# A change to a kernel

A Trainium2 kernel in raw Bass. Each change is traced through the code before it is run; then its result is given, and at the end why.

## The inputs

From the reference program:

~~~python
kernel_name = 'mk_prb_d1_jaxref_r4_9ba0bd'
~~~

The reference program's inputs, by name, type and shape:

~~~text
L0_attn_hidden_states: float32 [1, 2048, 512]
L0_attn_Wq: float32 [512, 384]
L0_attn_Wk: float32 [512, 384]
L0_attn_Wv: float32 [512, 768]
L0_attn_Wa: float32 [512, 6]
L0_attn_Wb: float32 [512, 6]
L0_attn_Wg: float32 [512, 768]
L0_attn_Wo: float32 [768, 512]
L0_attn_conv_wq: float32 [384, 4]
L0_attn_conv_wk: float32 [384, 4]
L0_attn_conv_wv: float32 [768, 4]
L0_attn_A_log: float32 [6]
L0_attn_dt_bias: float32 [6]
L0_attn_norm_weight: float32 [128]
L0_ffn_gate_cp: float32 [8134]
L0_ffn_up_cp: float32 [8134]
L0_ffn_down_cp: float32 [8134]
~~~

## The kernel

This version passes the check below. Parts that the changes do not touch are left out, as marked.

~~~python
import concourse.bass as bass
from concourse import mybir
from contextlib import ExitStack
import numpy as np
F32 = mybir.dt.float32
F16 = mybir.dt.float16
BF16 = mybir.dt.bfloat16
U8 = mybir.dt.uint8
ALU = mybir.AluOpType
ACT = mybir.ActivationFunctionType
T_ALL, D = 2048, 512
HB = D // 128
# ... lines 13 to 15 left out
NCH = ST // CH
NH, DK, DV = 6, 64, 128
NPAIR = NH // 2
KD, VD = NH * DK, NH * DV
TAPS = 4
NQK = 2 * KD // 128
NV = VD // 128
NBLK = NQK + NV
# ... lines 24 to 40 left out
    i = np.clip(np.floor(t).astype(np.int64), 0, NCP - 2)
    first = i.reshape(NCOL, 128)[:, 0]
    knot = (i.reshape(NCOL, 128) == first[:, None]).sum(axis=1)
    frac = (t.reshape(NCOL, 128)[:, 0] - first).astype(np.float32).reshape(128, NCR)
    step = (NCP - 1.0) / (n - 1)
    powers = np.stack([(np.arange(128) * step) ** k for k in range(4)])
    hi = powers.astype(np.float16)
    lo = (powers - hi).astype(np.float16)
    shift = np.arange(NCOL) - first
    cuts = [0] + [int(c) for c in np.nonzero(np.diff(shift))[0] + 1] + [NCOL]
    runs = [(a, b, int(first[a])) for a, b in zip(cuts[:-1], cuts[1:])]
    rows = np.arange(128, dtype=np.float32).reshape(128, 1)
    return runs, frac, knot.astype(np.float32), rows, np.concatenate([hi, lo, hi]).astype(np.float32)
class At:
    def __init__(self, reg, off):
        self.reg, self.off = reg, off
    def val(self, per, n):
        assert self.first() or self.off * per + n > 0
        return self.off * per + n if self.reg is None else self.reg * per + (self.off * per + n)
    def idx(self):
        return self.off if self.reg is None else self.reg + self.off
    def first(self):
        return self.reg is None and self.off == 0
class Steps:
    def __init__(self, per):
        self.per, self.n = per, 0
    def start(self, at):
        assert self.n in (0, self.per), (self.n, self.per)
        self.at, self.n = at, 0
    def next(self):
        self.n += 1
        return self.at.val(self.per, self.n)
def bank_uses():
# ... lines 74 to 82 stand in the diff
        order += [(2, ("D", c, 0)), (3, ("D", c, 1))] + [(4 + p, ("KQ", c, p)) for p in range(len(KQ_HEADS))]
    order += [(2, ("qsums",))]
    for k in range(NCH + 3):
        if k < NCH:
            order += [(2, ("X", k, 0)), (3, ("X", k, 1))]
        if 0 <= k - 1 < NCH:
            order += [(4, ("Y", k - 1)), (5, ("Z", k - 1, 0)), (6, ("Z", k - 1, 1))]
        if 0 <= k - 2 < NCH:
            order += [(7, ("X2", k - 2))]
        if 0 <= k - 3 < NCH:
            order += [(4, ("Z2", k - 3))]
    for c in range(NCH + 2):
        if c < NCH:
            order += [(2, ("KS", c, 0)), (3, ("KS", c, 1))]
        if c >= 2:
            order += [(7, ("WO", c - 2))]
        if c < NCH:
            order += [(4, ("U", c, 0)), (5, ("U", c, 1)), (6, ("QS", c, 0)), (7, ("QS", c, 1))]
        if 1 <= c <= NCH:
            order += [(5, ("OT", c - 1, 0)), (6, ("OT", c - 1, 1))]
        if c < NCH:
            order += [(4, ("dS", c)), (2, ("AU", c, 0)), (3, ("AU", c, 1))]
    per, table = [0] * 8, {}
    for bank, u in order:
        table[u] = (bank, per[bank])
        per[bank] += 1
    return table, per
class Preparation:
    def __init__(self, nc, A, scr, P, sb, sem, stage, spline, split):
        self.nc, self.A, self.scr, self.P = nc, A, scr, P
        self.stage = stage
        self.ab_stage = sb("ab_stage", [128, HB, 2 * NH])
        self.nw, self.nw_s = sb("nw", [128, 1]), sb("nw_s", [128, 1])
# ... lines 116 to 137 left out
        P = self.P
# ... lines 139 to 161 left out
    def load_small(self, sp):
        A, P, small_in = self.A, self.P, self.small_in
# ... lines 164 to 168 left out
        sp.dma_start(P.taps[:, NQK:NBLK, :], A.cwv.rearrange("(b p) t -> p b t", p=128)).then_inc(small_in, 16)
# ... lines 170 to 210 left out
        P = self.P
# ... lines 212 to 267 left out
    def constants(self, pool):
        P, const_made = self.P, self.const_made
# ... lines 270 to 290 left out
        made(g.memset(P.phalf[:], 0.5))
# ... lines 292 to 295 left out
def attend(nc, A, scr, P, nst=NST):
    uses, per = bank_uses()
    with ExitStack() as ctx:
# ... lines 299 to 302 left out
        NCHH = NCH * NH
# ... lines 304 to 308 left out
        kq = sb("kq", [128, NPAIR, 2, ST])
# ... lines 310 to 313 left out
        BA = sb("BA", [128, 2, NCHH, CH])
        eg = sb("eg", [128, 2, NH, CH])
        Tbd = sb("Tbd", [128, NCHH, CH])
        W = sb("W", [128, NCHH, CH])
# ... lines 318 to 333 left out
        sums = sb("sums", [128, 4 * NCHH])
        rk2, cj, eq, nk, gam, ngam, suf, ks = (sb(n, [128, NCHH]) for n in
                                               ("rk2", "cj", "eq", "nk", "gam", "ngam", "suf", "ks"))
# ... lines 337 to 343 left out
        sq = BA[:, 1, :, :].rearrange("p (n a) c -> p n (a c)", n=NQK)
# ... lines 345 to 351 left out
        ab_ready, ab_exp, ab_ln, g_ready = sem("ab_ready"), sem("ab_exp"), sem("ab_ln"), sem("g_ready")
        dve_step, t32_step = sem("dve_step"), sem("t32_step")
        halo_used, raw_ready, cv_ready, silu_done, sq_ready = (
            sem("halo_used"), sem("raw_ready"), sem("cv_ready"), sem("silu_done"), sem("sq_ready"))
        dec_ready, nk_ready, ks_ready = sem("dec_ready"), sem("nk_ready"), sem("ks_ready")
        gm_ready, a_masked = sem("gm_ready"), sem("a_masked")
        taps_ready, tap_step, v_conv = sem("taps_ready"), sem("tap_step"), sem("v_conv")
# ... lines 359 to 363 left out
        prep = Preparation(nc, A, scr, P, sb, sem,
                           [BA[:, 0, NCHH // 2 * i:NCHH // 2 * (i + 1), :].rearrange("p i c -> p (i c)") for i in range(2)]
# ... lines 366 to 376 left out
        def ready(eng, u, s):
            b, n = uses[u]
            eng.wait_ge(done[b], s.val(per[b], n + 1))
# ... lines 380 to 384 left out
        def _(pe):
# ... lines 386 to 403 left out
            def decay_products(s):
                ps, f = claim(("ab",), s)
                for t in (NCH - 2, NCH - 1):
                    ready(pe, ("ln", t), s)
# ... lines 408 to 411 left out
                                            hb == 0, hb == HB - 1)
                ins.then_inc(f, 1)
            def gate_products(s, c, h):
                ps, f = claim(("gate", c, h), s)
                col = 2 * KD + VD + 384 * h
                for hb in range(HB):
                    ins = split_product(ps[:, 0:384], P.w_hi[:, hb, col:col + 384], P.w_lo[:, hb, col:col + 384],
                                        x_hi[:, hb, CH * c:CH * c + CH], x_lo[:, hb, CH * c:CH * c + CH], True,
                                        hb == 0, hb == HB - 1)
                ins.then_inc(f, 1)
            def block_products(s, n):
                ps, f = claim(("blk", n), s)
                for hb in range(HB):
                    ins = split_product(ps[:], P.w_hi[:, hb, 128 * n:128 * n + 128], P.w_lo[:, hb, 128 * n:128 * n + 128],
                                        x_hi[:, hb, :], x_lo[:, hb, :], False, hb == 0, hb == HB - 1)
                ins.then_inc(f, 1)
            def norms(ps, col, s, which):
                for n in range(NPAIR * which, NPAIR * which + NPAIR):
                    pe.wait_ge(sq_ready, s.val(NQK, n + 1))
                    for c in range(NCH):
                        at = col + NH * c + 2 * (n % NPAIR)
                        ins = nc.tensor.matmul(ps[:, at:at + 2], square_of(n)[:, CH * c:CH * c + CH], P.pair[:], start=True, stop=True)
                return ins
            def token_sums(s):
                ps, f = claim(("sums",), s)
                pe.wait_ge(g_ready, s.val(1, 1))
                gv = g[:].rearrange("p c h -> p (c h)")
                for i, mask in enumerate((P.upto, P.after, P.ones)):
                    nc.tensor.matmul(ps[:, NCHH * i:NCHH * (i + 1)], mask[:], gv, start=True, stop=True)
                norms(ps, 3 * NCHH, s, 0).then_inc(f, 1)
            def query_sums(s):
                ps, f = claim(("qsums",), s)
# ... lines 444 to 450 stand in the diff
            def chunk_scores(s, c):
                pe.wait_ge(gm_ready, s.val(NCH, c + 1))
# ... lines 453 to 458 stand in the diff
                        rows = slice(DK * (h % 2), DK * (h % 2) + DK)
                        ins = nc.tensor.matmul(ps[:, 256 * k:256 * k + 256], kq[rows, h // 2, 0, CH * c:CH * c + CH],
                                               kq[rows, h // 2, :, CH * c:CH * c + CH], start=True, stop=True)
                    ins.then_inc(f, 1)
            def v_transposes(s, n):
                ps, f = claim(("vtr", n), s)
                pe.wait_ge(silu_done, s.val(NBLK, NQK + n + 1))
                for c in range(NCH):
                    ins = nc.tensor.transpose(ps[:, 128 * c:128 * c + 128], vT[:, n % 3, CH * c:CH * c + CH], P.ident[:])
                ins.then_inc(f, 1)
# ... lines 469 to 474 stand in the diff
                            for h in range(3):
                                i = ch(k, 2 * h + hf)
                                ins = nc.tensor.matmul(ps[:, 128 * h:128 * h + 128], BA[:, 0, i, :], Tbd[:, i, :], start=True, stop=True)
                            ins.then_inc(f, 1)
                    c = k - 1
                    if 0 <= c < NCH:
                        if c == 0:
                            pe.wait_ge(w_in, s.val(16 * NSUB, 16 * NSUB))
                        ps, f = claim(("Y", c), s)
                        for hf in range(2):
                            ready(pe, ("X", c, hf), s)
                        for h in range(NH):
                            ins = nc.tensor.matmul(ps[0:64, 64 * h:64 * h + 64], W[:, ch(c, h), 0:64],
                                                   eg[:, c % 2, h, 0:64], start=True, stop=True)
                        ins.then_inc(f, 1)
                        for hf in range(2):
                            ps, f = claim(("Z", c, hf), s)
                            for h in range(3):
                                i = 2 * h + hf
                                ins = nc.tensor.matmul(ps[:, 128 * h:128 * h + 128], eg[:, c % 2, i, :], W[:, ch(c, i), :], start=True, stop=True)
                            ins.then_inc(f, 1)
                    c = k - 2
                    if 0 <= c < NCH:
                        ps, f = claim(("X2", c), s)
                        ready(pe, ("Y", c), s)
                        for h in range(NH):
                            ins = nc.tensor.matmul(ps[:, 64 * h:64 * h + 64], BA[0:64, 0, ch(c, h), :],
                                                   T1[:, c % 2, h, :], start=True, stop=True)
                        ins.then_inc(f, 1)
                    c = k - 3
                    if 0 <= c < NCH:
                        ps, f = claim(("Z2", c), s)
                        ready(pe, ("X2", c), s)
                        for hf in range(2):
                            ready(pe, ("Z", c, hf), s)
# ... lines 510 to 520 left out
            def recur(s, c):
                if c >= 1:
                    ready(pe, ("dS", c - 1), s)
# ... lines 524 to 527 left out
                ready(pe, ("Z2", c), s)
                for hf in range(2):
                    ps, f = claim(("U", c, hf), s)
                    ready(pe, ("KS", c, hf), s)
# ... lines 532 to 539 left out
                for hf in range(2):
                    ready(pe, ("U", c, hf), s)
                for h in range(NH):
                    r = DK * (h % 2)
                    ins = nc.tensor.matmul(ps[r:r + DK, 128 * (h // 2):128 * (h // 2) + 128], ktok[:, c, DK * h:DK * h + DK],
                                           U[:, h, :], start=True, stop=True)
                ins.then_inc(f, 1)
                pe.wait_ge(a_masked, s.val(NCH, c + 1))
                for hf in range(2):
                    ps, f = claim(("AU", c, hf), s)
                    for h in range(hf, NH, 2):
                        ins = nc.tensor.matmul(ps[:, 128 * (h // 2):128 * (h // 2) + 128], BA[:, 1, ch(c, h), :], U[:, h, :], start=True, stop=True)
                    ins.then_inc(f, 1)
            def transpose_out(s, c):
                pe.wait_ge(og_ready, s.val(NCH, c + 1))
                for hf in range(2):
                    ps, f = claim(("OT", c, hf), s)
                    for h in range(3):
                        ins = nc.tensor.transpose(ps[:, 128 * h:128 * h + 128], O[:, c % 2, 2 * h + hf, :], P.ident[:])
                    ins.then_inc(f, 1)
            def project_out(s, c):
                ps, f = claim(("WO", c), s)
                for hf in range(2):
                    ready(pe, ("OT", c, hf), s)
                for h in range(NH):
                    ins = split_product(ps[:], P.wo_hi[:, h, :], P.wo_lo[:, h, :], og_hi[:, h, :], og_lo[:, h, :], True,
                                        h == 0, h == NH - 1)
                ins.then_inc(f, 1)
            def outputs_end(s, between):
                project_out(s, NCH - 2)
                between(0)
                transpose_out(s, NCH - 1)
                between(1)
                project_out(s, NCH - 1)
            def local(s, blocks):
                for n in blocks:
# ... lines 576 to 598 stand in the diff
            pe.wait_ge(prep.const_made, CONSTANTS)
            ln_transposes(s0, range(NCH))
            pe.wait_ge(prep.lo_done, 3)
            decay_products(s0)
            local(s0, range(NQK))
            pe.wait_ge(prep.lo_done, 9)
            with pe.Fori(0, nst - 1) as r:
                s, b = At(r, 1), At(r, 0)
                for c in range(NCH):
                    recur(b, c)
                    if c == 1:
                        ln_transposes(s, range(0, NCH // 2))
                    if c == 2:
                        ln_transposes(s, range(NCH // 2, NCH))
                decay_products(s)
                outputs_end(b, lambda n: block_products(s, n))
                local(s, range(2, NQK))
            b = At(None, nst - 1)
            for c in range(NCH):
                recur(b, c)
            outputs_end(b, lambda n: None)
        @block.vector
        def _(dve):
            steps = Steps(DVE_STEPS)
            t32 = Steps(T32_STEPS)
            v = nc.vector
            def ln_moments(s):
                dve.wait_ge(x_in, s.val(16, 16))
                for t in range(NCH):
                    v.bn_stats(stats[:, t, :], xb[:, t, :]).then_inc(ln_step, 1)
                dve.wait_ge(ln_step, s.val(LN_STEPS, NCH))
                def link_ln(ins, n):
                    ins.then_inc(ln_step, 1)
# ... lines 632 to 656 left out
            def decays(s):
                filled(dve, ("ab",), s)
                ps, d = out_of(("ab",))
                v.tensor_copy(ab[:].rearrange("p c n -> p (c n)"), ps[:, 0:2 * NCHH]).then_inc(d, 1)
                ready(dve, ("ab",), s)
# ... lines 662 to 665 left out
            def decays_end(s):
# ... lines 667 to 671 left out
                v.tensor_tensor(g[:], z[:], P.nega[:].unsqueeze(1).broadcast_to([128, NCH, NH]), ALU.mult).then_inc(g_ready, 1)
            def convolve(s, blocks):
                for i in range(TAPS):
                    for n in blocks:
                        if i == 0:
                            dve.wait_ge(raw_ready, s.val(NBLK, n + 1))
                            if not (s.first() and n < 2):
                                dve.wait_ge(silu_done, s.val(NBLK, n - 1))
# ... lines 680 to 693 left out
            def token_scales(s):
                filled(dve, ("sums",), s)
                ps, d = out_of(("sums",))
                v.tensor_copy(sums[:], ps[:, 0:4 * NCHH]).then_inc(d, 1)
                ready(dve, ("sums",), s)
                link(v.reciprocal(rk2[:], sums[:, 3 * NCHH:4 * NCHH]))
# ... lines 700 to 704 left out
            def query_scales(s):
# ... lines 706 to 708 left out
                v.tensor_scalar(eq[:], ps[:, 0:NCHH], DK * EPS / W_SCALE ** 2, None, ALU.mult).then_inc(d, 1)
            def k_tokens(s, c):
                filled(dve, ("ktr", c), s)
                ps, d = out_of(("ktr", c))
                v.tensor_tensor(ktok[:, c, :].rearrange("p (h k) -> p h k", h=NH), ps[:, 0:KD].rearrange("p (h k) -> p h k", h=NH),
                                ks[:, NH * c:NH * c + NH].unsqueeze(2).broadcast_to([128, NH, DK]), ALU.mult).then_inc(d, 1)
            def scores(s, c):
                for hf in range(2):
                    ready(dve, ("D", c, hf), s)
                for p, heads in enumerate(KQ_HEADS):
                    u = ("KQ", c, p)
                    filled(dve, u, s)
                    ps, d = out_of(u)
                    for k, h in enumerate(heads):
                        ins = v.scalar_tensor_tensor(out=BA[:, :, ch(c, h), :],
                                                     in0=ps[:, 256 * k:256 * k + 256].rearrange("p (k c) -> p k c", k=2),
                                                     scalar=cj[:, ch(c, h):ch(c, h) + 1],
                                                     in1=E[:, h, :].unsqueeze(1).broadcast_to([128, 2, CH]),
                                                     op0=ALU.mult, op1=ALU.mult)
                    ins.then_inc(d, 1)
            def invert_blocks(s):
                t32.start(s)
                def chain(ins):
                    n = t32.next()
                    ins.then_inc(t32_step, 1)
                    dve.wait_ge(t32_step, n)
                if not s.first():
                    dve.wait_ge(t_out, s.val(16, 0))
                    dve.wait_ge(tt_out, s.val(16, 0))
                chain(v.memset(tin[:], 0.0))
                chain(v.memset(tin[:, 0:SUB * SUB:SUB + 1], 1.0))
                dve.wait_ge(b_in, s.val(16, 16))
                tv = tin[:].rearrange("p (i c) -> p i c", i=SUB)
                for j in range(SUB - 1):
                    n, m = SUB - 1 - j, j + 1
                    prod = tmp[:, 0:n * m].rearrange("p (i c) -> p i c", i=n)
                    chain(v.tensor_tensor(prod, bin_[:, SUB * j + j + 1:SUB * j + SUB].unsqueeze(2).broadcast_to([NINST, n, m]),
                                          tv[:, j, 0:m].unsqueeze(1).broadcast_to([NINST, n, m]), ALU.mult))
                    chain(v.tensor_tensor(tv[:, j + 1:SUB, 0:m], tv[:, j + 1:SUB, 0:m], prod, ALU.subtract))
                chain(v.tensor_copy(bin_[:].rearrange("p (c i) -> p c i", c=SUB), tin[:].rearrange("p (i c) -> p c i", i=SUB)))
            def heads3(ps):
                return ps[:, 0:HALF].rearrange("p (h d) -> p h d", h=3)
# ... lines 751 to 756 stand in the diff
                            filled(dve, ("X", k, hf), s)
                            ps, d = out_of(("X", k, hf))
                            v.tensor_tensor(eg[:, k % 2, hf:NH:2, :], heads3(ps),
                                            P.level32[:].unsqueeze(1).broadcast_to([128, 3, CH]), ALU.mult).then_inc(d, 1)
                    c = k - 1
                    if 0 <= c < NCH:
                        filled(dve, ("Y", c), s)
                        ps, d = out_of(("Y", c))
                        v.tensor_tensor(T1[:, c % 2, :, :], Tbd[0:64, NH * c:NH * c + NH, 0:64], heads64(ps, 0),
                                        ALU.subtract).then_inc(d, 1)
                        for hf in range(2):
                            filled(dve, ("Z", c, hf), s)
                            ps, d = out_of(("Z", c, hf))
                            ws = W[:, NH * c + hf:NH * c + NH:2, :]
                            v.tensor_tensor(ws, ws, heads3(ps), ALU.subtract).then_inc(d, 1)
                    c = k - 3
                    if 0 <= c < NCH:
                        filled(dve, ("Z2", c), s)
                        ps, d = out_of(("Z2", c))
                        for hf in range(2):
                            ready(dve, ("Z", c, hf), s)
                        w = W[0:64, NH * c:NH * c + NH, 64:128]
                        v.tensor_tensor(w, w, heads64(ps, 0), ALU.subtract).then_inc(d, 1)
            def right_sides(s, c):
                for hf in range(2):
                    u = ("KS", c, hf)
                    filled(dve, u, s)
                    ps, d = out_of(u)
                    for h in range(hf, NH, 2):
                        ins = v.scalar_tensor_tensor(out=Rr[:, h, :], in0=ps[:, 128 * (h // 2):128 * (h // 2) + 128],
                                                     scalar=ngam[:, ch(c, h):ch(c, h) + 1], in1=V[:, c, h, :],
                                                     op0=ALU.mult, op1=ALU.add)
# ... lines 789 to 797 left out
            def outputs(s, c):
                for hf in range(2):
                    ready(dve, ("QS", c, hf), s)
                    u = ("AU", c, hf)
                    filled(dve, u, s)
                    ps, d = out_of(u)
                    o = O[:, c % 2, hf:NH:2, :]
                    v.tensor_tensor(o, heads3(ps), o, ALU.add).then_inc(d, 1)
            def mean_squares(s, c):
                dve.wait_ge(ss_ready, s.val(NCH, c + 1))
                v.scalar_tensor_tensor(out=t6[:, c % 2, :], in0=ss[:, c % 2, :], scalar=1.0 / (DV * W_SCALE ** 2),
                                       in1=eq[:, NH * c:NH * c + NH], op0=ALU.mult, op1=ALU.add).then_inc(t6_ready, 1)
            def gated(s, c):
                dve.wait_ge(rn_ready, s.val(NCH, c + 1))
                for h in range(NH):
                    o = O[:, c % 2, h, :]
                    ins = v.scalar_tensor_tensor(out=o, in0=o, scalar=rn[:, c % 2, h:h + 1],
                                                 in1=gate[:, c, DV * h:DV * h + DV], op0=ALU.mult, op1=ALU.mult)
                ins.then_inc(og_ready, 1)
            def og_part(s, c):
                for hf in range(2):
                    dve.wait_ge(oghi_ready, s.val(2 * NCH, 2 * c + hf + 1))
                    ps, d = out_of(("OT", c, hf))
                    hs = slice(hf, NH, 2)
                    v.tensor_tensor(og_lo[:, hs, :], heads3(ps), og_hi[:, hs, :], ALU.subtract).then_inc(d, 1)
            def residual(s, c):
                u = ("WO", c)
                filled(dve, u, s)
                ps, d = out_of(u)
                dve.wait_ge(xr_in[c % 2], s.val(16 * NCH // 2, 16 * (c // 2 + 1)))
                v.scalar_tensor_tensor(out=xr[:, c % 2, :], in0=ps[:], scalar=W_SCALE ** -2, in1=xr[:, c % 2, :],
                                       op0=ALU.mult, op1=ALU.add).then_inc(d, 1)
            def local(s, first):
                for n in range(first, NQK, 2):
# ... lines 832 to 840 stand in the diff
                invert_blocks(s)
                solve(s)
            def recur(b, c, following=None):
                right_sides(b, c)
                if following is not None:
                    ln_moments(following)
                if c >= 1:
                    mean_squares(b, c - 1)
                if c >= 2:
                    residual(b, c - 2)
                if c >= 1:
                    gated(b, c - 1)
                state(b, c)
                if following is not None:
                    ln_apply(following)
                if c >= 1:
                    og_part(b, c - 1)
                outputs(b, c)
            def outputs_end(b):
                mean_squares(b, NCH - 1)
                gated(b, NCH - 1)
                residual(b, NCH - 2)
                og_part(b, NCH - 1)
            s0 = At(None, 0)
            steps.start(s0)
            ln_moments(s0)
            ln_apply(s0)
            for i in range(2):
                prep.piece_low(dve, i)
            prep.decay_weights_low(dve)
            xn_parts(s0, range(NCH))
            prep.piece_low(dve, 2)
            prep.piece_low(dve, 3)
# ... lines 874 to 883 left out
            local(s0, NQK)
# ... lines 885 to 905 left out
        def _(act):
# ... lines 907 to 921 left out
            def gates(s, c, h):
                if not s.first():
                    act.wait_ge(og_ready, s.val(NCH, 0))
                u = ("gate", c, h)
                filled(act, u, s)
                ps, d = out_of(u)
                sc.activation(gate[:, c, 384 * h:384 * h + 384], ps[:, 0:384], ACT.Silu, scale=1.0 / W_SCALE).then_inc(d, 1)
            def raw_out(s, n):
                u = ("blk", n)
                filled(act, u, s)
                ps, d = out_of(u)
                if not (s.first() and n < 3):
                    act.wait_ge(raw_ready, s.val(NBLK, n - 2))
                    if 3 <= n < NQK + 3:
                        act.wait_ge(cv_ready, s.val(NQK, n - 2))
                    else:
                        act.wait_ge(v_conv, s.val(NV, (n - 2 if n < 3 else n - NQK - 2)))
                sc.activation(raw[:, n % 3, TAPS - 1:], ps[:], ACT.Copy, scale=1.0 / W_SCALE).then_inc(d, 1)
            def v_taps(s, n):
                i = n - NQK
                act.wait_ge(raw_ready, s.val(NBLK, n + 1))
                act.wait_ge(silu_done, s.val(NBLK, n - 1))
                if i >= 2:
                    act.wait_ge(v_conv, s.val(NV, i - 1))
                else:
                    filled(act, ("D", NCH - 1, 1), s)
                    ready(act, ("KQ", NCH - 1, len(KQ_HEADS) - 1), s)
# ... lines 949 to 954 left out
            def v_tokens(s, n):
                u = ("vtr", n)
                filled(act, u, s)
                ps, d = out_of(u)
                if n == 0:
                    act.wait_ge(nk_ready, s.val(1, 1))
                for c in range(NCH):
                    ins = sc.activation(V[:, c, n, :], ps[:, 128 * c:128 * c + 128], ACT.Copy, scale=nk[:, ch(c, n):ch(c, n) + 1])
                ins.then_inc(d, 1)
            def silu(s, n):
                if n < NQK:
                    act.wait_ge(cv_ready, s.val(NQK, n + 1))
                    dst = kq[:, n % NPAIR, n // NPAIR, :]
                else:
                    act.wait_ge(v_conv, s.val(NV, n - NQK + 1))
                    dst = vT[:, n % 3, :]
                    if n - NQK >= 3:
                        filled(act, ("vtr", n - NQK - 3), s)
                sc.activation(dst, cv[:, n % 2, :], ACT.Silu).then_inc(silu_done, 1)
            def decay_exps(s):
                ready(act, ("sums",), s)
                tot = sums[:, 2 * NCHH:3 * NCHH].rearrange("p (c b r) -> p c b r", c=NCH, r=2)
                sc.activation(gam[:], sums[:, 0:NCHH], ACT.Exp).then_inc(dec_ready, 1)
                sc.activation(suf[:], sums[:, NCHH:2 * NCHH], ACT.Exp).then_inc(dec_ready, 1)
                for r in range(2):
                    rows = slice(DK * r, DK * r + DK)
                    sc.activation(gC[rows, :, :], tot[rows, :, :, r], ACT.Exp).then_inc(dec_ready, 1)
            def pair_exps(s, c):
                if c:
                    ready(act, ("KQ", c - 1, len(KQ_HEADS) - 1), s)
                for hf in range(2):
                    u = ("D", c, hf)
                    filled(act, u, s)
                    ps, d = out_of(u)
                    sc.activation(E[:, hf:NH:2, :], ps[:, 0:HALF].rearrange("p (h c) -> p h c", h=3), ACT.Exp).then_inc(d, 1)
            def local(s):
                for n in range(NQK):
                    raw_out(s, n)
                    if n == 1:
                        decays(s)
                    if s.first() and n >= 2:
                        prep.piece_high(act, n + 2)
                    if n >= 2:
                        silu(s, n - 2)
# ... lines 999 to 1023 stand in the diff
                    sc.activation(X2s[:, c % 2, :, :], ps[:, 0:64 * NH].rearrange("p (h c) -> p h c", h=NH), ACT.Copy).then_inc(d, 1)
            def q_state(s, c):
                for hf in range(2):
                    u = ("QS", c, hf)
                    filled(act, u, s)
                    ps, d = out_of(u)
                    for h in range(hf, NH, 2):
                        ins = sc.activation(O[:, c % 2, h, :], ps[:, 128 * (h // 2):128 * (h // 2) + 128], ACT.Copy,
                                            scale=gam[:, ch(c, h):ch(c, h) + 1])
                    ins.then_inc(d, 1)
            def updates(s, c):
                for hf in range(2):
                    u = ("U", c, hf)
                    filled(act, u, s)
                    ps, d = out_of(u)
                    sc.activation(U[:, hf:NH:2, :], ps[:, 0:HALF].rearrange("p (h d) -> p h d", h=3), ACT.Copy).then_inc(d, 1)
            def squares(s, c):
                if c:
                    act.wait_ge(ss_ready, s.val(NCH, c))
                for h in range(NH):
                    if h < 2:
                        ready(act, ("AU", c, h), s)
                    ins = sc.activation(junk[:, h, :], O[:, c % 2, h, :], ACT.Square, accum_out=ss[:, c % 2, h:h + 1])
                ins.then_inc(ss_ready, 1)
            def og_high(s, c):
                for hf in range(2):
                    u = ("OT", c, hf)
                    filled(act, u, s)
                    ps, _ = out_of(u)
                    sc.activation(og_hi[:, hf:NH:2, :], ps[:, 0:HALF].rearrange("p (h c) -> p h c", h=3),
                                  ACT.Copy).then_inc(oghi_ready, 1)
            def recur(b, c):
# ... lines 1056 to 1090 left out
        def _(pool):
            g_ = nc.gpsimd
            def ln_scale(s):
                pool.wait_ge(ln_stats, s.val(1, 1))
                g_.tensor_tensor(out=rstd[:], in0=mv[:, :, 1], in1=P.mhalf[:, 0:NCH], op=ALU.pow).then_inc(ln_rstd, 1)
            def spill(s):
                for t in (NCH - 2, NCH - 1):
                    ready(pool, ("ln", t), s)
                pool.dma_start(scr.xh[s.idx()], x_hi[:].rearrange("p b c -> p (b c)")).then_inc(spilled, 16)
                pool.dma_start(scr.xl[s.idx()], x_lo[:].rearrange("p b c -> p (b c)")).then_inc(spilled, 16)
            def norm_scale(s, c):
                pool.wait_ge(t6_ready, s.val(NCH, c + 1))
                g_.tensor_tensor(out=rn[:, c % 2, :], in0=t6[:, c % 2, :], in1=P.mhalf[:, 0:NH], op=ALU.pow).then_inc(rn_ready, 1)
            def halo(s, n):
                ready(pool, ("blk", n), s)
                g_.tensor_tensor(out=raw[:, n % 3, 0:TAPS - 1], in0=P.halo[:, n, :], in1=P.zeros[:], op=ALU.add).then_inc(halo_used, 1)
                pool.wait_ge(halo_used, s.val(NBLK, n + 1))
                g_.tensor_tensor(out=P.halo[:, n, :], in0=raw[:, n % 3, ST:ST + TAPS - 1], in1=P.zeros[:], op=ALU.add).then_inc(raw_ready, 1)
            def add_taps(s, n):
                i = n - NQK
                tp, c = tap_products[i % 2], cv[:, n % 2, :]
                pool.wait_ge(taps_ready, s.val(NV, i + 1))
                g_.tensor_tensor(out=c, in0=c, in1=tp[:, 0, :], op=ALU.add).then_inc(tap_step, 1)
                g_.tensor_tensor(out=tp[:, 1, :], in0=tp[:, 1, :], in1=tp[:, 2, :], op=ALU.add).then_inc(tap_step, 1)
                pool.wait_ge(tap_step, s.val(2 * NV, 2 * i + 2))
                g_.tensor_tensor(out=c, in0=c, in1=tp[:, 1, :], op=ALU.add).then_inc(v_conv, 1)
            def square(s, n):
                pool.wait_ge(silu_done, s.val(NBLK, n + 1))
                src = kq[:, n % NPAIR, n // NPAIR, :]
                g_.tensor_tensor(out=square_of(n), in0=src, in1=src, op=ALU.mult).then_inc(sq_ready, 1)
            def masked_g(s, c):
                if c:
                    filled(pool, ("D", c - 1, 1), s)
                g_.tensor_tensor(out=gm[:], in0=P.upto[:].unsqueeze(1).broadcast_to([128, NH, CH]),
                                 in1=g[:, c, :].unsqueeze(2).broadcast_to([128, NH, CH]), op=ALU.mult).then_inc(gm_ready, 1)
            def mask_weights(s, c):
                ready(pool, ("KQ", c, len(KQ_HEADS) - 1), s)
                a = BA[:, 1, NH * c:NH * c + NH, :]
                g_.tensor_tensor(out=a, in0=a, in1=P.upto[:].unsqueeze(1).broadcast_to([128, NH, CH]),
                                 op=ALU.mult).then_inc(a_masked, 1)
# ... lines 1131 to 1156 stand in the diff
            ln_scale(s0)
            spill(s0)
            local(s0)
            pool.wait_ge(prep.coef_out, 12 * 16)
            g_.memset(Tbd[:], 0.0)
            g_.memset(W[:], 0.0).then_inc(prep.cleared, 1)
            with pool.Fori(0, nst - 1) as r:
                s, b = At(r, 1), At(r, 0)
                ln_scale(s)
                norm_scale(b, 0)
                norm_scale(b, 1)
                spill(s)
                for c in range(2, NCH):
                    norm_scale(b, c)
                g_.memset(W[:], 0.0)
                local(s)
            b = At(None, nst - 1)
            for c in range(NCH):
                norm_scale(b, c)
        @block.sync
        def _(sp):
            def load_x(s, b):
                if b is not None:
                    sp.wait_ge(v_conv, b.val(NV, NV))
                sp.dma_start(xb[:], x_v[s.idx()]).then_inc(x_in, 16)
            def load_residual(s, c):
                if not (s.first() and c < 2):
                    sp.wait_ge(y_out[c % 2], s.val(16 * NCH // 2, 16 * (c // 2)))
                sp.dma_start(xr[:, c % 2, :], xr_v[s.idx(), c]).then_inc(xr_in[c % 2], 16)
            def store_y(s, c):
                ready(sp, ("WO", c), s)
                sp.dma_start(y_v[s.idx(), c], xr[:, c % 2, :]).then_inc(y_out[c % 2], 16)
# ... lines 1189 to 1193 left out
            def exchange(s):
                ready(sp, ("KQ", NCH - 1, len(KQ_HEADS) - 1), s)
# ... lines 1196 to 1239 left out
DVE_STEPS = 3 * NQK + 5 + 2
# ... lines 1241 to 1500 left out
class Persistent:
    def __init__(self, sb):
# ... lines 1503 to 1505 left out
        self.taps, self.dtb, self.nega = sb("taps", [128, NBLK, TAPS]), sb("dtb", [128, NH]), sb("nega", [128, NH])
        self.ident, self.ones, self.after, self.upto, self.level32 = (
            sb(n, [128, 128]) for n in ("ident", "ones", "after", "upto", "level32"))
        self.pair = sb("pair", [128, 2])
        self.mhalf, self.phalf = sb("mhalf", [128, NCH * NH]), sb("phalf", [128, NCH * NH])
        self.S, self.halo, self.zeros = (
            sb("S", [128, NPAIR, DV]), sb("halo", [128, NBLK, TAPS - 1]), sb("zeros", [128, TAPS - 1]))
# ... lines 1513 to 1519 left out
        P = Persistent(sb)
# ... lines 1521 to 1538 left out
~~~

## The check

Each version is built for the chip and then run in the instruction-level simulator with its race detector on. The run must end, and the outputs must be finite and agree with the reference within bounds. A version can fail by a data race, a semaphore race, a deadlock, NaN or inf, wrong values, a read of memory that it has not written, or a refusal by the build. The simulator fills memory that was never written with NaN and refuses most reads of bytes that still belong to an earlier tile. The race detector takes semaphore waits and drains, with what follows from them, as order. Queue order serves between TensorE's matmuls and transposes, except in the row-tile case below; on another engine it does not order a compute instruction's write after an earlier compute instruction's read, whatever the distance. It also counts as data races, when nothing orders them, two engines on one PSUM bank and 32-partition quadrant, reads included; two matmuls from different row tiles of one tiling mode into one bank and quadrant; and two Pool instructions in which different Q7 cores both read or both write the same 16 partitions, the cores being counted from each operand's start partition. A wait on an engine's compute instruction covers its earlier compute instructions. Most reads of SBUF or PSUM bytes last written under another tensor's name are refused, padding included.

## Change 1, to the kernel above

~~~diff
--- before.py
+++ after.py
@@ -74,9 +74,9 @@
     order = []
     ring = [("ln", t) for t in range(NCH)] + [("ab",)]
     gates = [("gate", c, h) for c in range(NCH) for h in range(2)]
-    ring += [("blk", n) for n in range(NQK)] + gates[:4] + [("ktr", c) for c in range(NCH)]
+    ring += [("blk", n) for n in range(NQK)] + gates[:2] + [("ktr", c) for c in range(NCH)]
     for n in range(NV):
-        ring += [("blk", NQK + n)] + gates[4 + n:5 + n]
+        ring += [("blk", NQK + n)] + gates[2 + n:3 + n]
     ring += [("vtr", n) for n in range(NV)]
     order += [(i % 2, u) for i, u in enumerate(ring)] + [(2, ("sums",))]
     for c in range(NCH):
@@ -444,7 +444,6 @@
                 norms(ps, 0, s, 1).then_inc(f, 1)
             def k_transposes(s, c):
                 ps, f = claim(("ktr", c), s)
-                pe.wait_ge(silu_done, s.val(NBLK, NQK))
                 for b in range(NPAIR):
                     ins = nc.tensor.transpose(ps[:, 128 * b:128 * b + 128], kq[:, b, 0, CH * c:CH * c + CH], P.ident[:])
                 ins.then_inc(f, 1)
@@ -453,6 +452,8 @@
                 for hf in range(2):
                     ps, f = claim(("D", c, hf), s)
                     nc.tensor.matmul(ps[:, 0:HALF], P.after[:], gm[:, hf:NH:2, :], start=True, stop=True).then_inc(f, 1)
+                if c == 0:
+                    pe.wait_ge(silu_done, s.val(NBLK, NQK))
                 for p, heads in enumerate(KQ_HEADS):
                     ps, f = claim(("KQ", c, p), s)
                     for k, h in enumerate(heads):
@@ -469,6 +470,8 @@
             def solve(s):
                 pe.wait_ge(tbd_in, s.val(16 * NSUB, 16 * NSUB))
                 for k in range(NCH + 3):
+                    if 1 <= k < NV - 1:
+                        v_transposes(s, k + 1)
                     if k < NCH:
                         for hf in range(2):
                             ps, f = claim(("X", k, hf), s)
@@ -576,23 +579,22 @@
                     block_products(s, n)
                 if s.first():
                     pe.wait_ge(prep.lo_done, 5)
-                for i in range(4):
-                    if i == 2:
-                        token_sums(s)
+                for i in range(2):
                     gate_products(s, i // 2, i % 2)
-                for c in range(NCH):
-                    k_transposes(s, c)
+                token_sums(s)
                 for c in range(NCH):
                     chunk_scores(s, c)
+                    if c < NCH // 2:
+                        k_transposes(s, 2 * c)
+                        k_transposes(s, 2 * c + 1)
                 if s.first():
                     pe.wait_ge(prep.lo_done, 7)
                 for n in range(NV):
                     block_products(s, NQK + n)
                     if n == 0:
                         query_sums(s)
-                    if n < 4:
-                        gate_products(s, 2 + n // 2, n % 2)
-                for n in range(NV):
+                    gate_products(s, (n + 2) // 2, n % 2)
+                for n in range(2):
                     v_transposes(s, n)
                 solve(s)
             s0 = At(None, 0)
@@ -751,6 +753,7 @@
             def heads64(ps, lo_):
                 return ps[lo_:lo_ + 64, 0:64 * NH].rearrange("p (h d) -> p h d", h=NH)
             def solve(s):
+                dve.wait_ge(v_conv, s.val(NV, NV - 1))
                 for k in range(NCH + 3):
                     if k < NCH:
                         for hf in range(2):
@@ -832,9 +835,10 @@
                     convolve(s, (n, n + 1))
                 token_scales(s)
                 for c in range(NCH):
-                    k_tokens(s, c)
-                for c in range(NCH):
                     scores(s, c)
+                    if c < NCH // 2:
+                        k_tokens(s, 2 * c)
+                        k_tokens(s, 2 * c + 1)
                 query_scales(s)
                 if s.first():
                     prep.spline_coefficients(dve)
@@ -999,25 +1003,23 @@
                 gates(s, 0, 0)
                 gates(s, 0, 1)
                 silu(s, NQK - 2)
-                gates(s, 1, 0)
-                gates(s, 1, 1)
                 silu(s, NQK - 1)
                 decay_exps(s)
                 for c in range(NCH):
                     pair_exps(s, c)
                 for n in range(NV):
                     raw_out(s, NQK + n)
+                    if n == NV - 1:
+                        silu(s, NQK + n - 2)
                     v_taps(s, NQK + n)
-                    if n < 4:
-                        gates(s, 2 + n // 2, n % 2)
-                    if n >= 1:
+                    gates(s, (n + 2) // 2, n % 2)
+                    if n in (1, 2, 3, NV - 1):
                         silu(s, NQK + n - 1)
                 v_tokens(s, 0)
                 v_tokens(s, 1)
                 silu(s, NBLK - 1)
-                for n in range(2, NV):
-                    v_tokens(s, n)
                 for c in range(NCH):
+                    v_tokens(s, c + 2)
                     u = ("X2", c)
                     filled(act, u, s)
                     ps, d = out_of(u)
@@ -1131,26 +1133,26 @@
             def local(s):
                 for n in range(NQK):
                     halo(s, n)
+                    if n == 4:
+                        pool.wait_ge(g_ready, s.val(1, 1))
+                        masked_g(s, 0)
                     if n >= 2:
                         square(s, n - 2)
                 square(s, NQK - 2)
+                ready(pool, ("sums",), s)
+                g_.tensor_tensor(out=nk[:], in0=sums[:, 3 * NCHH:4 * NCHH], in1=P.phalf[:, 0:NCHH],
+                                 op=ALU.pow).then_inc(nk_ready, 1)
+                masked_g(s, 1)
                 square(s, NQK - 1)
-                pool.wait_ge(g_ready, s.val(1, 1))
-                masked_g(s, 0)
-                for c in range(NCH):
+                for c in range(1, NCH):
                     if c + 1 < NCH:
                         masked_g(s, c + 1)
-                    if c >= 1:
-                        mask_weights(s, c - 1)
+                    mask_weights(s, c - 1)
                 for n in range(NQK, NBLK + 1):
                     if n < NBLK:
                         halo(s, n)
                     if n > NQK:
                         add_taps(s, n - 1)
-                    if n == NQK + 2:
-                        ready(pool, ("sums",), s)
-                        g_.tensor_tensor(out=nk[:], in0=sums[:, 3 * NCHH:4 * NCHH], in1=P.phalf[:, 0:NCHH],
-                                         op=ALU.pow).then_inc(nk_ready, 1)
                 mask_weights(s, NCH - 1)
             s0 = At(None, 0)
             prep.constants(pool)
~~~

### Trace

**Step 1. Hunks in order.**
- bank_uses: the ring on banks 0/1 takes gates[:2] before ktr, and one gate after each v block.
- k_transposes: the silu_done wait (NQK) goes. chunk_scores: the same wait is added at c==0 between D and KQ.
- PE solve: v_transposes(k+1) for 1<=k<NV-1. PE local: two gates, sums, scores with ktr between, six block/gate pairs, vtr 0 and 1, solve.
- DVE solve: new wait on v_conv for NV-1. DVE local: k_tokens(2c), k_tokens(2c+1) after scores(c), c<2.
- ACT local: gates(1,*) move late, the silu order changes, and v_tokens(c+2) goes before X2(c).
- Pool local: masked_g(0) at n==4, nk earlier, masked_g(1) before square(5).

**Step 2. Does the ring match the PE order?** D=512 and full-bank `ps[:]` blocks give ST=512, CH=128, NCH=4, NQK=6, NV=6, NBLK=12. Ring indices: ln 0-3, ab 4, blk0-5 at 5-10, gate00 11, gate01 12, ktr 13-16, blk6 17, gate10 18, and so on to blk11 27, gate31 28, then vtr0-5 at 29-34. `gate_products(s, (n + 2) // 2, n % 2)` gives (1,0), (1,1), (2,0), (2,1), (3,0), (3,1), equal to gates[2+n]. The total stays 35. PE issues in this order, with vtr2-5 inside solve. ACT takes blk then gate in the same order. Per-bank counts agree.

**Step 3. May the transposes read kq without their own wait?** ktr0 follows chunk_scores(0) on PE. At c==0 that runs `pe.wait_ge(silu_done, s.val(NBLK, NQK))` before KQ, so the sequencer has passed it. D(0) reads only P.after and gm, so it needs no silu. KQ(0) stands after the wait.

**Step 4. PE against DVE on banks 0/1 and 2-7.** ktr0 (13, bank 1) needs gate00 out, and ktr1 (14, bank 0) needs gate01 out; ACT does both before decay_exps. ktr2 needs k_tokens(0), which DVE runs after scores(0), and scores(0) needs KQ(0) filled and D(0) exps. All of these precede ktr2. blk6 (17) needs k_tokens(2), run after scores(1), whose KQ(1) precedes blk6. This closes. k_tokens reads ks with no wait of its own and still follows token_scales. The lines that make ks are left out, but moving k_tokens later on DVE takes no order away.

**Step 5. Pool's earlier waits: is there a cycle?** At n==4 halo(4) has run, then g_ready is needed. PE token_sums needs sq_ready 3, so square(2) must not depend on sums; it depends only on g_ready and silu(2). g comes from DVE decays_end, fed by ab and by ACT decays at n==1. The cycle would need decays_end behind convolve of blocks 4 and 5, which need halo(5). In the steady stage, convolves in local run straight into token_scales with no decays_end between, so g precedes local. The first stage's DVE calls are left out, so its place there cannot be read.

Next, nk waits for sums ready: PE has squares 0-2, and DVE has all convolves, since halo(5) is done. masked_g(1) waits for D(0,1) filled; D(0) needs gm_ready 1 and sums out of bank 2, not silu_done. Had the new PE wait stood before D, square(5) would only be delayed. square(5) then feeds sq_ready 6, used by query_sums after all scores. D(1) needs gm_ready 2, already given. Then masked_g(2), mask_weights(0), masked_g(3), mask_weights(1), mask_weights(2), as before. gm increments number 1, 2, 3, 4 in order.

**Step 6. Is gm overwritten too early?** In the previous stage Pool's mask_weights(3) waited for KQ(3,last), filled after D(3,1), so old readers are finished. masked_g(1) keeps its `filled(pool, ("D", c - 1, 1), s)`. gm's definition is left out; whether its bytes serve first-stage staging cannot be seen.

**Step 7. ACT v loop by hand.** v_taps of block m waits silu_done m-1.
- m=6 and 7 need 5 and 6: done.
- m=8 needs 7: silu(6) at n=1.
- m=9 needs 8: silu(7) at n=2.
- m=10 needs 9: silu(8) at n=3.
- m=11 needs 10: silu(9), placed before v_taps at n==5.

silu(9) waits for vtr0 filled. PE must pass blk11 (27), gate31 (28) and vtr0 (29). gate31's bank 0 needs gate30 out, done at n=4; vtr0's bank 1 needs blk11 out, which raw_out(11) has just done. vtr0 wants silu_done 7. Closed. silu(10) waits for vtr1 (30, bank 0), which needs gate31 out; gates(3,1) precedes silu(10) on ACT. Closed too.

**Step 8. silu(11) waits for vtr2, now inside PE solve.** PE needs tbd_in, then X(0) on banks 2 and 3. tbd comes from DVE invert_blocks and SP, whose exchange waits for KQ(3,last); neither shows a need for silu(11). The exchange details are left out. vtr2 (31, bank 1) needs v_tokens(0), before silu(11) on ACT, and silu_done 9. v_tokens(0) needs nk_ready, given early. So silu(11) proceeds once v_conv is 6; Pool's add_taps(11) needs only v_taps(11).

**Step 9. Solve trips.**
- k=1: vtr2, X(1), Y(0), Z(0). X(1) needs DVE to evacuate X(0), which needs v_conv 5.
- k=2: vtr3 (bank 0) needs v_tokens(1) and silu_done 10; then X2(0).
- k=3: vtr4 needs v_tokens(2), before X2(0) on ACT, and silu_done 11. X2(1) needs X2(0) out.
- k=4: vtr5 needs v_tokens(3) and silu_done 12.
- k=5: X2(3); ACT takes v_tokens(5) first, filled at k=4.

No trip waits backwards.

**Step 10. What did the removed early transposes order?** Formerly X(0) followed vtr5, hence silu_done 12 and v_conv 6. Now it follows only vtr1. DVE writes eg in solve. v_taps for i<2 waits for D(3,1) filled and KQ(3,last) ready, so the tap products borrow scratch from gm and E, plausibly sharing bytes with eg. The new `dve.wait_ge(v_conv, s.val(NV, NV - 1))` covers i=0..4, so tap_products[0] is free, while i=5 uses tap_products[1]. load_x waits for the full v_conv NV, which fits slot 1 lying in xb and slot 0 in eg. The definition is left out; the printed waits agree with that reading. T1 and X2s are also written earlier relative to vT; no printed line gives them shared bytes.

**Step 11. V and vT.** vT slot 2 (block 8) is rewritten by silu(11) only after vtr2 is filled. V is complete for right_sides: v_tokens(5) precedes X2(3) on ACT, PE waits for `ready(pe, ("X2", c), s)` before Z2(3), and DVE waits for Z2(3). PSUM sharing is guarded by claim, filled and ready. Row tiles in KQ are unchanged, and the new neighbours are in banks 0/1.

**Step 12. Weighing.** No fault follows from the printed lines. The riskiest new access is DVE's write of eg while the last tap product is live; the v_conv wait of NV-1 closes it if slot 0 is the shared one. Remaining doubt lies in unseen aliases and the first stage's place of decays_end. The forecast is that the version passes.

Verdict before the run: it passes the check (chance of passing: 73 in 100).

### Result

The version passed the check.

## Why change 1 passed

A near version failed with a data race:

~~~text
RaceCondition: Single-core race (core 0)
READ(kq) without proper synchronization with prior op WRITE(kq) which is Activation instruction #36, but this READ is only synchronized with Activation instructions through #33.
Prior Instruction I-3775 : ACT Activation wait:S[cv_ready]>=5 out=[dt.float32@kq_set+1536:[[3072, 128], [1, 512]]] in=[dt.float32@cv_set:[[1024, 128], [1, 512]], 0, 1, 0] func=ActivationFunctionType.Silu  update:S[silu_done]++1
[cut]
~~~

From that version to this one:

~~~diff
--- before.py
+++ after.py
@@ -445,5 +445,4 @@
             def k_transposes(s, c):
                 ps, f = claim(("ktr", c), s)
-                pe.wait_ge(silu_done, s.val(NBLK, NQK))
                 for b in range(NPAIR):
                     ins = nc.tensor.transpose(ps[:, 128 * b:128 * b + 128], kq[:, b, 0, CH * c:CH * c + CH], P.ident[:])
@@ -454,4 +453,6 @@
                     ps, f = claim(("D", c, hf), s)
                     nc.tensor.matmul(ps[:, 0:HALF], P.after[:], gm[:, hf:NH:2, :], start=True, stop=True).then_inc(f, 1)
+                if c == 0:
+                    pe.wait_ge(silu_done, s.val(NBLK, NQK))
                 for p, heads in enumerate(KQ_HEADS):
                     ps, f = claim(("KQ", c, p), s)
@@ -753,4 +754,5 @@
                 return ps[lo_:lo_ + 64, 0:64 * NH].rearrange("p (h d) -> p h d", h=NH)
             def solve(s):
+                dve.wait_ge(v_conv, s.val(NV, NV - 1))
                 for k in range(NCH + 3):
                     if k < NCH:
@@ -1008,7 +1010,9 @@
                 for n in range(NV):
                     raw_out(s, NQK + n)
+                    if n == NV - 1:
+                        silu(s, NQK + n - 2)
                     v_taps(s, NQK + n)
                     gates(s, (n + 2) // 2, n % 2)
-                    if n >= 1:
+                    if n in (1, 2, 3, NV - 1):
                         silu(s, NQK + n - 1)
                 v_tokens(s, 0)
~~~

The easiest place to break is the first read of `kq`. Change 1 runs `chunk_scores(0)` before any `k_transposes`, and both used to rely on the wait at the head of `k_transposes`. In the passing version, `pe.wait_ge(silu_done, s.val(NBLK, NQK))` at `c == 0` stands between D(0) and KQ(0). D(0) reads only `P.after` and `gm`. One wait on the in-order PE queue also covers the later KQ products and the `ktr` transposes.

The near version had the wait only inside `k_transposes`, first called after `chunk_scores(0)`. Its message names the write with `cv_ready>=5` at `kq_set+1536`. Counted in elements, 1536 is 1024 + 512, the q half of pair 1. That is `silu` of block 4, since 4 % 3 = 1 and 4 // 3 = 1. The message does not name the reader; it is likely a KQ(0) matmul whose operand `kq[rows, h // 2, :, ...]` takes k and q together. The waits before it reach Activation only through #33, while the write is #36. `norms` in `token_sums` waits for `sq_ready` 3, which covers blocks 0 to 2.

The deciding rule comes from the stated check and the message: a read needs a semaphore chain to the write on another engine. The skill overview also says that engines synchronise only through semaphores.

On a chip. No chip run of this version is shown, and a pass in the simulator leaves that open.

The trace in hindsight. The forecast was right. Step 3 decided the race on `kq`: it placed the `silu_done` wait before KQ(0) and carried it to the transposes that follow. Recounted: 4 + 1 + 6 + 2 + 4 + 12 + 6 = 35 ring entries, vtr0 at 29, and the `silu_done` values in steps 7 to 9 agree with the code. Step 10 rested on a guess about where the tap products lie, and steps 4, 5, 6 and 8 each leaned on left-out lines. The pass settles for the simulator that those aliases and the first-stage place of `decays_end` do no harm; it does not show which bytes are shared.

To carry over. When a change moves one consumer of a buffer ahead of another on the same queue, check that the wait on the producer stands before the new first reader, and that it covers every block that reader touches.
